# A change to a kernel

A Trainium2 kernel in Tile. Each change is traced through the code before it is run; then its result is given, and at the end why.

## The kernel

This version passes the check below.

~~~python
from collections import defaultdict
from contextlib import ExitStack
import concourse.bass as bass
import concourse.tile as tile
from concourse import mybir
from concourse.masks import make_identity
from concourse._compat import with_exitstack
F32 = mybir.dt.float32
I32 = mybir.dt.int32
AF = mybir.ActivationFunctionType
ALU = mybir.AluOpType
AX = mybir.AxisListType
PSUM = bass.MemoryType.PSUM
DRAM = bass.MemoryType.DRAM
@with_exitstack
def kernel_body(
    ctx: ExitStack,
    tc: tile.TileContext,
    x: bass.AP,
    src: bass.AP,
    mask: bass.AP,
    wqT: bass.AP,
    bq: bass.AP,
    wkT: bass.AP,
    bk: bass.AP,
    wvT: bass.AP,
    bv: bass.AP,
    lut: bass.AP,
    gate_idxT: bass.AP,
    up_idxT: bass.AP,
    down_idxT: bass.AP,
    out: bass.AP,
):
    nc = tc.nc
    P = 128
    B, C, T = x.shape
    HEADS, D = 16, 16
    LUT = lut.shape[0]
    INTER = gate_idxT.shape[1]
    NEG = 1.0e6
    EPS = 1e-5
    QK = 0.25
    NCH = T // P
    NCC = C // P
    NK = B * NCC
    NU = 2 * NK
    NH = T // P
    NO = (INTER + P - 1) // P
    AHEAD = 7
    NSTEP = NCH * NU
    PIECE = INTER // 4
    FIRST = 3
    ctx.enter_context(tc.manual_schedule())
    cpool = ctx.enter_context(tc.tile_pool(name="const", bufs=1))
    wpool = ctx.enter_context(tc.tile_pool(name="ffnw", bufs=1))
    rpool = ctx.enter_context(tc.tile_pool(name="res", bufs=2))
    xpool = ctx.enter_context(tc.tile_pool(name="xT", bufs=3))
    dpool = ctx.enter_context(tc.tile_pool(name="dram", bufs=1, space=DRAM))
    ps_a = ctx.enter_context(tc.tile_pool(name="ps_a", bufs=2, space=PSUM))
    ps_b = ctx.enter_context(tc.tile_pool(name="ps_b", bufs=4, space=PSUM))
    ident = cpool.tile([P, P], F32, tag="ident", name="ident")
    make_identity(nc, ident)
    eps = cpool.tile([P, 1], F32, tag="eps", name="eps")
    nc.vector.memset(eps, EPS)
    lut_b = cpool.tile([P, LUT], F32, tag="lut", name="lut_b")
    lut_x = cpool.tile([P, LUT // 2], I32, tag="lutx", name="lut_x")
    wg = wpool.tile([P, NH, INTER], F32, tag="wg", name="wg")
    wu = wpool.tile([P, NH, INTER], F32, tag="wu", name="wu")
    mcomp = cpool.tile([P, B, 32], F32, tag="mcomp", name="mcomp")
    x2_d = [dpool.tile([P, T], F32, tag=f"x2_{k}", name=f"x2_{k}") for k in range(NK)]
    def row_stats(pool, mv, xt, name):
        st = pool.tile([P, 6], F32, tag="bn", name=f"bn_{name}")
        nc.vector.bn_stats(st, xt)
        nc.vector.bn_aggr(mv, st)
    def row_rstd(mv, rstd, nmr):
        nc.scalar.activation(rstd, mv[:, :, 1], AF.Sqrt, bias=eps)
        nc.vector.reciprocal(rstd, rstd)
        nc.vector.scalar_tensor_tensor(nmr, mv[:, :, 0], -1.0, rstd, ALU.mult, ALU.mult)
    lut_i = lut_b.bitcast(I32)
    def look_up(pool, dst, it, name):
        rows, n = it.shape
        v = nc.vector
        def new(tag):
            return pool.tile([P, n], I32, tag=tag, name=f"{tag}_{name}")[:rows]
        m, ops = [], []
        def low():
            m.append(new("b0"))
            v.tensor_scalar(m[0], it, 31, 31, ALU.logical_shift_left, ALU.arith_shift_right)
        def bit(i):
            m.append(new(f"b{i}"))
            v.tensor_scalar(m[i], it, 1 << i, None, ALU.bitwise_and)
        ops.append(low)
        for i in range(1, 4):
            ops.append(lambda i=i: bit(i))
        d = dst.bitcast(I32)
        got = {}
        def leaf(k, to):
            a, c = lut_x[:rows, k : k + 1], lut_i[:rows, 2 * k : 2 * k + 1]
            v.tensor_scalar(to, m[0], a, c, ALU.bitwise_and, ALU.bitwise_xor)
            got[k] = to
        def join(level, k, k2):
            v.copy_predicated(got[k], m[level], got[k2])
        ops.append(lambda: leaf(0, d))
        ops.append(lambda: leaf(1, new("ta")))
        ops.append(lambda: join(1, 0, 1))
        ops.append(lambda: leaf(2, new("tb")))
        ops.append(lambda: leaf(3, new("ta")))
        ops.append(lambda: join(1, 2, 3))
        ops.append(lambda: join(2, 0, 2))
        ops.append(lambda: leaf(4, new("tb")))
        ops.append(lambda: leaf(5, new("ta")))
        ops.append(lambda: join(1, 4, 5))
        ops.append(lambda: leaf(6, new("tc")))
        ops.append(lambda: leaf(7, new("ta")))
        ops.append(lambda: join(1, 6, 7))
        ops.append(lambda: join(2, 4, 6))
        ops.append(lambda: join(3, 0, 4))
        return ops
    xTs = {}
    mvs = cpool.tile([P, NK, 2], F32, tag="mvs", name="mvs")
    rstds = cpool.tile([P, NK], F32, tag="rstds", name="rstds")
    nmrs = cpool.tile([P, NK], F32, tag="nmrs", name="nmrs")
    x2s, xns = {}, {}
    def load_x2(k):
        x2s[k] = rpool.tile([P, T], F32, tag="x2", name=f"x2t_{k}", bufs=4)
        nc.sync.dma_start(x2s[k], x2_d[k])
        return x2s[k]
    def stats2(k):
        row_stats(rpool, mvs[:, k, :], x2s.pop(k), f"f{k}")
    def rstd2(lo, hi):
        at = slice(4 * lo, 4 * hi)
        row_rstd(mvs[:, at, :], rstds[:, at], nmrs[:, at])
    def norm2(k):
        xns[k] = rpool.tile([P, T], F32, tag="xn2", name=f"xn2_{k}", bufs=2)
        nc.vector.tensor_scalar(
            xns[k], x2s.pop(k), rstds[:, k : k + 1], nmrs[:, k : k + 1], ALU.mult, ALU.add
        )
    def turn2(k):
        n, t = divmod(k, 4)
        if t == 0:
            xTs[n] = xpool.tile([P, NH, 4 * P], F32, tag="xT", name=f"xT_{n}")
        pt = ps_b.tile([P, 512], F32, tag="b", name=f"pt_{k}")
        xn = xns.pop(k)
        for h in range(NH):
            nc.tensor.transpose(pt[:, h * P : (h + 1) * P], xn[:, h * P : (h + 1) * P], ident)
        nc.scalar.copy(xTs[n][:, :, t * P : (t + 1) * P], pt.rearrange("p (h r) -> p h r", r=P))
    with ExitStack() as att:
        ac = att.enter_context(tc.tile_pool(name="att_const", bufs=1))
        p1 = att.enter_context(tc.tile_pool(name="att1", bufs=1))
        p2 = att.enter_context(tc.tile_pool(name="att2", bufs=2))
        pp = att.enter_context(tc.tile_pool(name="att_p", bufs=3))
        lp = att.enter_context(tc.tile_pool(name="lookup", bufs=1))
        wq = ac.tile([P, NCC, C], F32, tag="wq", name="wq")
        wk = ac.tile([P, NCC, C], F32, tag="wk", name="wk")
        wv = ac.tile([P, NCC, C], F32, tag="wv", name="wv")
        bvb = ac.tile([P, C], F32, tag="bvb", name="bvb")
        rows = ac.tile([B * NCH + 2 * NCC, P], F32, tag="rows", name="rows")
        cols = ac.tile([P, B * NCH + 2 * NCC], F32, tag="cols", name="cols")
        bqc = cols[:, B * NCH : B * NCH + NCC]
        bkc = cols[:, B * NCH + NCC : B * NCH + 2 * NCC]
        mrows = ac.tile([P, T], F32, tag="mrows", name="mrows")
        mq16, mk16 = mrows[0:B], mrows[32 : 32 + B]
        ones = mrows[96:104]
        mv1 = ac.tile([P, NK, 2], F32, tag="mv1", name="mv1")
        rstd1 = ac.tile([P, NK], F32, tag="rstd1", name="rstd1")
        nmr1 = ac.tile([P, NK], F32, tag="nmr1", name="nmr1")
        qps = [ac.tile([P, T], F32, tag=f"qp{i}", name=f"qp{i}") for i in range(4)]
        kps = [ac.tile([P, T], F32, tag=f"kp{i}", name=f"kp{i}") for i in range(4)]
        vas = [ac.tile([P, NCH, HEADS, 32], F32, tag=f"va{i}", name=f"va{i}") for i in range(2)]
        qds = [dpool.tile([8, 32, T], F32, tag=f"qd{i}", name=f"qd{i}") for i in range(2)]
        kds = [dpool.tile([8, 32, T], F32, tag=f"kd{i}", name=f"kd{i}") for i in range(2)]
        def times(row, n):
            return row.rearrange("p (o t) -> p o t", o=1).to_broadcast([1, n, T])
        xss = {}
        def load_xs(b):
            for o in range(NCC):
                xss[b, o] = rpool.tile([P, T], F32, tag="x2", name=f"xs_{b}_{o}", bufs=4)
                nc.sync.dma_start(xss[b, o], x[b, o * P : (o + 1) * P, :])
        def stats1(b):
            for o in range(NCC):
                row_stats(p2, mv1[:, b * NCC + o, :], xss.pop((b, o)), f"a{b}_{o}")
        def rstd1_of(lo, hi):
            at = slice(lo * NCC, hi * NCC)
            row_rstd(mv1[:, at, :], rstd1[:, at], nmr1[:, at])
        inp = {}
        def load_b(b):
            xn = p2.tile([P, NCC, T], F32, tag="xn", name=f"xn_{b}")
            nc.sync.dma_start(xn, x[b].rearrange("(o p) t -> p o t", p=P))
            cx = p2.tile([P, NCC, T], F32, tag="ctx", name=f"ctx_{b}")
            nc.sync.dma_start(cx, src[b].rearrange("(o p) t -> p o t", p=P))
            mb = p2.tile([P, T], F32, tag="mb", name=f"mb_{b}")
            nc.sync.dma_start(mb, mask[b, 0].partition_broadcast(P))
            inp[b] = (cx, xn, mb)
        def norm1(b, eng):
            xn = inp[b][1]
            for o in range(NCC):
                i = b * NCC + o
                eng.tensor_scalar(
                    xn[:, o, :], xn[:, o, :], rstd1[:, i : i + 1], nmr1[:, i : i + 1],
                    ALU.mult, ALU.add,
                )
        def set_ones(i):
            t = vas[i].rearrange("p c (h e) d -> p c h e d", e=2)
            for e in range(2):
                nc.gpsimd.memset(t[:, :, :, e, 16 * (1 - e) : 16 * (2 - e)], 1.0)
        cx0 = p2.tile([P, NCC, T], F32, tag="ctx", name="ctx_0")
        xn0 = p2.tile([P, NCC, T], F32, tag="xn", name="xn_0")
        mb0 = p2.tile([P, T], F32, tag="mb", name="mb_0")
        inp[0] = (cx0, xn0, mb0)
        for o in range(NCC):
            nc.sync.dma_start(xn0[:, o, :], x[0, o * P : (o + 1) * P, :])
        nc.scalar.dma_start(wk, wkT.rearrange("(o p) n -> p o n", p=P))
        nc.scalar.dma_start(cx0, src[0].rearrange("(o p) t -> p o t", p=P))
        nc.sync.dma_start(mk16, mask[:, 0, :])
        nc.sync.dma_start(mb0, mask[0, 0].partition_broadcast(P))
        w0 = pp.tile([P, 4, NCC, P], F32, tag="pt", name="w0")
        nc.gpsimd.memset(w0, 0.0)
        nc.gpsimd.memset(ones, 1.0)
        brow = pp.tile([P, P], F32, tag="pt", name="brow")
        nc.vector.memset(brow, 0.0)
        nc.vector.memset(brow[0:64, 16:P:32], NEG / QK)
        for i in range(2):
            nc.vector.memset(brow[64:P, 16 + i : P : 32], 1.0)
        mbk = pp.tile([P, T], F32, tag="pt", name="mbk")
        nc.sync.dma_start(mbk, mask[0, 0].partition_broadcast(P))
        nc.sync.dma_start(wq, wqT.rearrange("(o p) n -> p o n", p=P))
        for i, w in enumerate((bq, bk)):
            for e in range(2):
                at = 64 * i + 32 * e
                nc.gpsimd.dma_start(
                    brow[at : at + 1].rearrange("o (j e d) -> o j e d", e=2, d=D)[:, :, 0],
                    w[0:P].rearrange("(o j e d) -> o j e d", o=1, e=2, d=D)[:, :, e],
                )
        n = B * NCH
        nc.gpsimd.dma_start(rows[0:n], mask.rearrange("b o (c p) -> (b o c) p", p=P))
        for i, w in enumerate((bq, bk)):
            at = n + NCC * i
            nc.gpsimd.dma_start(rows[at : at + NCC], w.rearrange("(o p) -> o p", p=P))
        nc.gpsimd.dma_start(mq16, mask[:, 0, :])
        nc.scalar.dma_start(wv, wvT.rearrange("(o p) n -> p o n", p=P))
        nc.scalar.dma_start(bvb, bv.partition_broadcast(P))
        nc.scalar.dma_start(lut_b, lut.partition_broadcast(P))
        zeros = rpool.tile([P, T], F32, tag="rb", name="zeros", bufs=1)
        nc.gpsimd.memset(zeros, 0.0)
        def fill_rows():
            for i in (1, 0):
                nc.gpsimd.dma_start(kds[i][:, 18:32, :], zeros[0 : 8 * 14])
                nc.gpsimd.dma_start(qds[i][:, 17:32, :], zeros[0 : 8 * 15])
                nc.gpsimd.dma_start(kds[i][:, 17, :], ones)
        def load_mcomp():
            for h in range(8):
                nc.gpsimd.dma_start(
                    mcomp[16 * h : 16 * (h + 1)],
                    mask[:, 0, :].rearrange("b (a f) -> a b f", f=32),
                )
        def pad(i, e):
            w = (wk, wq)[i]
            to = w0[:, 2 * i + e].rearrange("p o (j r) -> p o j r", r=32)[:, :, :, 0:16]
            of = w[:, :, 0:P].rearrange("p o (j e d) -> p o j e d", e=2, d=D)[:, :, :, e]
            if i == 0:
                nc.vector.tensor_copy(to, of)
            else:
                nc.vector.tensor_scalar(to, of, QK, None, ALU.mult)
        def first_tile(which, e):
            i, to, m = (0, kps[e], mbk) if which == "k" else (1, qps[e], mb0)
            ps = ps_b.tile([P, 512], F32, tag="b", name=f"p{which}_first{e}")
            for o in range(NCC):
                nc.tensor.matmul(
                    ps, w0[:, 2 * i + e, o, :], inp[0][i][:, o, :],
                    start=(o == 0), stop=(o == NCC - 1),
                )
            at = 64 * (1 - i) + 32 * e
            nc.vector.scalar_tensor_tensor(to, ps, bcol[:, at : at + 1], m, ALU.add, ALU.mult)
        def warm(n):
            for _ in range(n):
                ps = ps_b.tile([P, 512], F32, tag="b", name="warm")
                nc.tensor.transpose(ps[:, :P], ident, ident)
        warm(60)
        nc.vector.tensor_scalar(mk16, mk16, -1.0, None, ALU.add)
        nc.sync.dma_start(mbk[16:P:32, :], times(mk16[0:1], 4))
        nc.sync.dma_start(mbk[17:P:32, :], ones[0:4])
        for o in range(NCC):
            row_stats(p2, mv1[:, o, :], xn0[:, o, :], f"a0_{o}")
        pad(0, 0)
        rstd1_of(0, 1)
        norm1(0, nc.vector)
        pad(1, 0)
        pc = ps_b.tile([P, 512], F32, tag="b", name="pbrow")
        nc.tensor.transpose(pc[:, :P], brow, ident)
        bcol = pp.tile([P, P], F32, tag="pt", name="bcol")
        nc.vector.tensor_copy(bcol[:, 64:P], pc[:, 64:P])
        nc.vector.tensor_scalar(bcol[:, 0:64], pc[:, 0:64], QK, None, ALU.mult)
        first_tile("k", 0)
        first_tile("q", 0)
        pc = ps_b.tile([P, 512], F32, tag="b", name="pcols")
        n += 2 * NCC
        nc.tensor.transpose(pc[:, :n], rows[:n], ident[:n, :n])
        nc.vector.tensor_copy(cols, pc[:, :n])
        nc.vector.tensor_scalar(bqc, bqc, QK, None, ALU.mult)
        nc.vector.tensor_scalar(mq16, mq16, NEG, None, ALU.mult)
        def lut_diff():
            pairs = lut_i.rearrange("p (k two) -> p two k", two=2)
            nc.vector.tensor_tensor(lut_x, pairs[:, 0], pairs[:, 1], ALU.bitwise_xor)
        nat = {}
        def project(k, which):
            b, oc = divmod(k, NCC)
            cx, xn, mb = inp[b]
            w, src_t = (wk, cx) if which == "k" else (wq, xn)
            ps = ps_b.tile([P, 512], F32, tag="b", name=f"p{which}_{k}")
            for o in range(NCC):
                nc.tensor.matmul(
                    ps, w[:, o, oc * P : (oc + 1) * P], src_t[:, o, :],
                    start=(o == 0), stop=(o == NCC - 1),
                )
            t = p1.tile([P, T], F32, tag=f"nat{which}", name=f"nat{which}_{k}")
            if which == "k":
                nc.scalar.activation(t, ps, AF.Identity, bias=bkc[:, oc : oc + 1])
            else:
                nc.scalar.activation(t, ps, AF.Identity, bias=bqc[:, oc : oc + 1], scale=QK)
            nc.gpsimd.tensor_tensor(t, t, mb, ALU.mult)
            nat[which, k] = t
        def send(k, which):
            b = k // NCC
            d, m16 = (kds, mk16) if which == "k" else (qds, mq16)
            nc.sync.dma_start(d[k % 2][:, 16, :], times(m16[b : b + 1], 8))
            nc.sync.dma_start(d[k % 2][:, 0:16, :], nat.pop((which, k)))
        def fetch(k, e):
            i = 2 * (k % 2) + e
            for d, tiles in ((kds, kps), (qds, qps)):
                nc.sync.dma_start(tiles[i], d[k % 2].rearrange("(j e) r t -> e j r t", e=2)[e])
        def project_v(k, i):
            b, half = divmod(k, 2)
            cx = inp[b][0]
            c = 2 * half + i
            ps = ps_b.tile([P, 512], F32, tag="b", name=f"pv_{b}_{c}")
            for o in range(NCC):
                nc.tensor.matmul(
                    ps[:, :C], cx[:, o, c * P : (c + 1) * P], wv[:, o, :],
                    start=(o == 0), stop=(o == NCC - 1),
                )
            vt = p2.tile([P, C], F32, tag="vt", name=f"vt_{b}_{c}")
            nc.scalar.copy(vt, ps[:, :C])
            nc.gpsimd.tensor_tensor(vt, vt, bvb, ALU.add)
            v4 = vt.rearrange("p (h e d) -> p e h d", e=2, d=D)
            a4 = vas[b % 2][:, c].rearrange("p (h e) d -> p e h d", e=2)
            m = cols[:, b * NCH + c : b * NCH + c + 1]
            for e in range(2):
                nc.gpsimd.tensor_scalar(
                    a4[:, e, :, 16 * e : 16 * e + 16], v4[:, e], m, None, ALU.mult
                )
        nms, pts, us = {}, {}, {}
        def scores(sa, sb):
            ua, ca = divmod(sa, NCH) if sa is not None else (None, None)
            ub, cb = divmod(sb, NCH) if sb is not None else (None, None)
            if ca == 0:
                nms[ua] = p2.tile([P, 4, NCH], F32, tag="nm", name=f"nm_{ua}")
            if sb is not None:
                pts[sb] = pp.tile([P, 4, T], F32, tag="pt", name=f"pt_{ub}_{cb}")
            pairs = []
            for half in range(2):
                pa = None
                pbs = {}
                if sa is not None:
                    pa = ps_a.tile([P, 2, 512], F32, tag="a", name=f"pa_{ua}_{ca}_{half}")
                for jj in range(2):
                    if sa is not None:
                        j = 2 * half + jj
                        at = slice(32 * j, 32 * j + 32)
                        nc.tensor.matmul(
                            pa[:, jj, :], qps[ua % 4][at, ca * P : (ca + 1) * P],
                            kps[ua % 4][at, :], start=True, stop=True,
                        )
                    if sb is not None:
                        j = 2 * (1 - half) + jj
                        at = slice(32 * j, 32 * j + 32)
                        pb = ps_b.tile([P, 512], F32, tag="b", name=f"pb_{ub}_{cb}_{j}")
                        nc.tensor.matmul(
                            pb, kps[ub % 4][at, cb * P : (cb + 1) * P],
                            qps[ub % 4][at, :], start=True, stop=True,
                        )
                        pbs[j] = pb
                pairs.append((half, pa, pbs))
            for half, pa, pbs in pairs:
                if pa is not None:
                    nc.vector.tensor_reduce(
                        nms[ua][:, 2 * half : 2 * half + 2, ca], pa, AX.X, ALU.max, negate=True
                    )
                for j, pb in pbs.items():
                    nc.scalar.activation(pts[sb][:, j, :], pb, AF.Exp)
        def turn_max(u):
            ps = ps_b.tile([P, 512], F32, tag="b", name=f"pmx_{u}")
            nm = nms.pop(u).rearrange("p j c -> p (j c)")
            nc.tensor.transpose(ps[: 4 * NCH, :P], nm, ident)
            mx = p2.tile([4 * NCH, P], F32, tag="mx", name=f"mx_{u}")
            nc.vector.tensor_copy(mx, ps[: 4 * NCH, :P])
            nc.gpsimd.dma_start(qps[u % 4][17 : P : 32, :].rearrange("j (c t) -> j c t", t=P), mx)
        def apply_v(u, half):
            k, e = divmod(u, 2)
            b, oc = divmod(k, NCC)
            ps = ps_b.tile([P, 512], F32, tag="b", name=f"pv_{u}_{half}")
            for i in range(2):
                c = 2 * half + i
                pt = pts.pop(NCH * u + c)
                for j in range(4):
                    nc.tensor.matmul(
                        ps[32 * j : 32 * j + 32, :], vas[b % 2][:, c, 8 * oc + 2 * j + e, :],
                        pt[:, j, :], start=(i == 0), stop=(i == 1),
                    )
            us[u, half] = rpool.tile([P, T], F32, tag=f"us{half}", name=f"us_{u}_{half}", bufs=5 - 4 * half)
            nc.scalar.copy(us[u, half], ps)
        dens, rbs = {}, {}
        def add_halves(u):
            a, b = us[u, 0], us.pop((u, 1))
            nc.gpsimd.tensor_tensor(a, a, b, ALU.add)
        def take_sums(k, e):
            if e == 0:
                dens[k] = rpool.tile([P, 32], F32, tag="den", name=f"den_{k}")
            s = us[2 * k + e, 0][16 * (1 - e) : P : 32, :]
            nc.sync.dma_start(
                dens[k][64 * e : 64 * e + 64, :], s.rearrange("j (a f) -> j a f", f=32)
            )
        def merge(k):
            a, b = us[2 * k, 0], us.pop((2 * k + 1, 0))
            for j in range(4):
                at = slice(32 * j + 16, 32 * j + 32)
                nc.sync.dma_start(a[at, :], b[at, :])
        def invert(k):
            d = dens[k]
            nc.vector.reciprocal(d, d)
            nc.vector.tensor_tensor(d, d, mcomp[:, k // NCC, :], ALU.mult)
        def send_sums(k):
            d = dens.pop(k)
            rd = dpool.tile([8, T], F32, tag=f"rd{k % 2}", name=f"rd_{k}")
            for e in range(2):
                nc.sync.dma_start(
                    rd.rearrange("(j e) t -> e j t", e=2)[e], d[64 * e : 64 * e + 64, :]
                )
            rbs[k] = rd
        def spread_sums(k):
            rb = rpool.tile([P, T], F32, tag="rb", name=f"rb_{k}", bufs=1)
            nc.sync.dma_start(
                rb, rbs[k].rearrange("h (o t) -> h o t", o=1).to_broadcast([8, 16, T])
            )
            b, oc = divmod(k, NCC)
            xr = rpool.tile([P, T], F32, tag="xr", name=f"xr_{k}", bufs=1)
            nc.sync.dma_start(xr, x[b, oc * P : (oc + 1) * P, :])
            rbs[k] = (rb, xr)
        def finish_rows(k):
            rb, xr = rbs.pop(k)
            u = us.pop((2 * k, 0))
            nc.gpsimd.tensor_tensor(rb, u, rb, ALU.mult)
            nc.gpsimd.tensor_tensor(xr, xr, rb, ALU.add)
            nc.sync.dma_start(x2_d[k], xr)
        lumps, after = defaultdict(list), defaultdict(list)
        for u in range(NU):
            lumps[4 * u + 2].append(lambda u=u: apply_v(u, 0))
            lumps[4 * u + 4].append(lambda u=u: apply_v(u, 1))
            after[4 * u + 5].append(lambda u=u: add_halves(u))
        lumps[-7].append(lambda: project(1, "k"))
        lumps[-6].append(lambda: project(1, "q"))
        after[-7].append(lambda: (pad(0, 1), pad(1, 1)))
        lumps[-5].append(lambda: first_tile("k", 1))
        lumps[-4].append(lambda: first_tile("q", 1))
        after[-6].append(lambda: send(1, "k"))
        after[-5].append(lambda: send(1, "q"))
        after[-2].append(lambda: fetch(1, 0))
        lumps[-1].append(lambda: project(2, "k"))
        lumps[0].append(lambda: project(2, "q"))
        after[1] += [lambda: send(2, "k"), lambda: send(2, "q")]
        for k in range(1, NK):
            t = 8 * k
            if k > 2:
                lumps[t - 21].append(lambda k=k: project(k, "q"))
                lumps[t - 17].append(lambda k=k: project(k, "k"))
                after[t - 19].append(lambda k=k: send(k, "q"))
                after[t - 15].append(lambda k=k: send(k, "k"))
            if k > 1:
                after[t - 12].append(lambda k=k: fetch(k, 0))
            after[t - 8].append(lambda k=k: fetch(k, 1))
        for k in range(NK):
            t = 8 * k
            after[t + 7].append(lambda k=k: take_sums(k, 0))
            after[t + 11].append(lambda k=k: (take_sums(k, 1), merge(k)))
            after[t + 13].append(lambda k=k: invert(k))
            after[t + 14].append(lambda k=k: send_sums(k))
            after[t + 17].append(lambda k=k: spread_sums(k))
            after[t + 19].append(lambda k=k: finish_rows(k))
        for u in range(NU):
            lumps[4 * u - 3].append(lambda u=u: turn_max(u))
        lumps[-3].append(lambda: project_v(0, 0))
        lumps[-2] += [lambda: project_v(0, 1), lambda: project_v(1, 0)]
        lumps[-1].append(lambda: project_v(1, 1))
        for k in range(2, NK):
            for i in range(2):
                lumps[8 * k - 15 + 4 * i].append(lambda k=k, i=i: project_v(k, i))
        for b in range(2, B):
            after[16 * b - 31].append(lambda b=b: load_b(b))
            after[16 * b - 25].append(lambda b=b: norm1(b, nc.gpsimd))
        stats_at = {1: -2, 2: 1, 3: 2, 4: 4, 5: 5}
        for b in range(6, B):
            stats_at[b] = 3 * (b - 6) + 9
        for b in range(1, B):
            if b > 2:
                after[stats_at[b] - 3].append(lambda b=b: load_xs(b))
            after[stats_at[b]].append(lambda b=b: stats1(b))
        for lo, hi in ((1, 2), (2, 6), (6, B)):
            after[stats_at[hi - 1]].append(lambda lo=lo, hi=hi: rstd1_of(lo, hi))
        after[-8] += [fill_rows, lambda: (load_xs(1), load_b(1), load_piece(lp, 0))]
        after[-7].append(lambda: set_ones(0))
        after[-4].append(lambda: set_ones(1))
        after[-2].append(lambda: norm1(1, nc.gpsimd))
        after[-2].append(lambda: load_xs(2))
        after[2].append(load_mcomp)
        after[-1].append(lut_diff)
        pieces = [
            (w, idx, h, k)
            for k in range(4)
            for w, idx in ((wg, gate_idxT), (wu, up_idxT))
            for h in range(NH)
        ]
        EARLY = 24
        its = {}
        def load_piece(pool, i):
            w, idx, h, k = pieces[i]
            it = pool.tile([P, PIECE], I32, tag="idx", name=f"idx_{i}", bufs=2)
            nc.sync.dma_start(it, idx[h * P : (h + 1) * P, k * PIECE : (k + 1) * PIECE])
            its[i] = it
        def lookups(pool, lo, hi):
            if lo not in its:
                load_piece(pool, lo)
            for i in range(lo, hi):
                w, idx, h, k = pieces[i]
                ops = look_up(pool, w[:, h, k * PIECE : (k + 1) * PIECE], its.pop(i), f"{i}")
                if i + 1 < hi:
                    load_piece(pool, i + 1)
                for op in ops:
                    op()
                    yield
        early = lookups(lp, 0, EARLY)
        busy = {s for s in stats_at.values()} | {4 * u - 3 for u in range(NU)}
        NT = 4 * FIRST
        turns = NSTEP - 2 * NT
        for i in range(NT):
            after[turns - 5 - 3 * (NT - i)].append(lambda i=i: load_x2(i))
            after[turns - 3 - 3 * (NT - i)].append(lambda i=i: stats2(i))
            busy.add(turns - 3 - 3 * (NT - i))
            after[turns - 3 + 2 * i].append(lambda i=i: load_x2(i))
            after[turns + 2 * i].append(lambda i=i: norm2(i))
            lumps[turns + 1 + 2 * i].append(lambda i=i: turn2(i))
        after[turns - 4].append(lambda: rstd2(0, FIRST))
        for s in range(min(min(after), min(lumps)), NSTEP + 2):
            sa = s + AHEAD if 0 <= s + AHEAD < NSTEP else None
            sb = s if 0 <= s < NSTEP else None
            if sa is not None or sb is not None:
                scores(sa, sb)
            for fn in lumps.pop(s, ()):
                fn()
            for fn in after.pop(s, ()):
                fn()
            if s >= 0:
                n = 0 if s in stats_at.values() else 1 if s in busy else 2
                for _ in range(n + (3 if sa is None else 0)):
                    next(early, None)
        for _ in early:
            pass
        for s in sorted(lumps):
            for fn in lumps[s]:
                fn()
        last = []
        for s in sorted(after):
            last += after[s]
    with ExitStack() as ffn:
        wd_pool = ffn.enter_context(tc.tile_pool(name="wd", bufs=1))
        lp = ffn.enter_context(tc.tile_pool(name="lookup2", bufs=1))
        f1 = ffn.enter_context(tc.tile_pool(name="ffn1", bufs=1))
        wd = wd_pool.tile([P, NO, T], F32, tag="wd", name="wd")
        nblocks = NK // 4
        def rows_of(o):
            return min(P, INTER - o * P)
        def lookups_d():
            for o in range(NO):
                rows = rows_of(o)
                it = lp.tile([P, T], I32, tag="idx", name=f"idx_d{o}", bufs=2)
                nc.sync.dma_start(it[:rows], down_idxT[o * P : o * P + rows, :])
                for op in look_up(lp, wd[:rows, o, :], it[:rows], f"d{o}"):
                    op()
                    yield
        hts = {n: [] for n in range(nblocks)}
        def gate_up(n, o):
            rows = rows_of(o)
            at = slice(o * P, o * P + rows)
            ps = ps_a.tile([P, 2, 512], F32, tag="a", name=f"pgu_{n}_{o}")
            for i, w in enumerate((wg, wu)):
                for h in range(NH):
                    nc.tensor.matmul(
                        ps[:rows, i, :], w[:, h, at], xTs[n][:, h, :],
                        start=(h == 0), stop=(h == NH - 1),
                    )
            sg = rpool.tile([P, 4 * P], F32, tag="us0", name=f"sg_{n}_{o}", bufs=5)
            nc.scalar.activation(sg[:rows], ps[:rows, 0, :], AF.Silu)
            ht = f1.tile([P, 4 * P], F32, tag="ht", name=f"ht_{n}_{o}", bufs=FIRST * NO + 1)
            nc.vector.tensor_tensor(ht[:rows], sg[:rows], ps[:rows, 1, :], ALU.mult)
            hts[n].append((ht, rows))
        def down(n):
            hs = hts.pop(n)
            for t in range(4):
                xr = load_x2(4 * n + t)
                po = ps_b.tile([P, 512], F32, tag="b", name=f"po_{n}_{t}")
                for o, (ht, rows) in enumerate(hs):
                    nc.tensor.matmul(
                        po, ht[:rows, t * P : (t + 1) * P], wd[:rows, o, :],
                        start=(o == 0), stop=(o == NO - 1),
                    )
                ob = rpool.tile([P, T], F32, tag=("rb", "xr")[t % 2], name=f"ob_{n}_{t}", bufs=1)
                nc.vector.tensor_tensor(ob, po, xr, ALU.add)
                b, o = divmod(4 * n + t, NCC)
                nc.sync.dma_start(out[b, o * P : (o + 1) * P, :], ob)
        def preparing(n):
            k = 4 * n
            def at(i):
                if n >= nblocks:
                    return
                if i == 0:
                    for t in range(4):
                        load_x2(k + t)
                elif i == 1:
                    for t in range(4):
                        stats2(k + t)
                    rstd2(n, n + 1)
                    load_x2(k)
                elif i <= 9:
                    t = (i - 2) // 2
                    if i % 2:
                        turn2(k + t)
                    else:
                        norm2(k + t)
                        if t < 3:
                            load_x2(k + t + 1)
            return at
        late = lookups(lp, EARLY, len(pieces))
        late_d = lookups_d()
        def fill(n):
            for _ in range(n):
                if next(late, 1) == 1:
                    next(late_d, None)
        for o in range(NO):
            for n in range(FIRST):
                gate_up(n, o)
                if (o, n) == (0, 0):
                    for fn in last:
                        fn()
                fill(11)
        for _ in late:
            pass
        for _ in late_d:
            pass
        for n in range(FIRST):
            xTs.pop(n)
        prep = preparing(FIRST)
        for n in range(FIRST):
            down(n)
            for i in range(4 * n, 4 * n + 4):
                prep(i)
        for n in range(FIRST, nblocks):
            prep = preparing(n + 1)
            for o in range(NO):
                gate_up(n, o)
                prep(o)
            xTs.pop(n)
            down(n)
_INS = [
    ("x", False),
    ("ctx_2048", False),
    ("mask_Bx1x2048_fk1", False),
    ("L0_xattn_Wq", True),
    ("L0_xattn_bq", False),
    ("L0_xattn_Wk", True),
    ("L0_xattn_bk", False),
    ("L0_xattn_Wv", True),
    ("L0_xattn_bv", False),
    ("L0_ffn_lut", False),
    ("L0_ffn_gate_idx", True),
    ("L0_ffn_up_idx", True),
    ("L0_ffn_down_idx", True),
]
_OUTS = [((16, 256, 512), "float32")]
def kernel(**inputs):
    import numpy as _np
    import concourse.bacc as _bacc
    import concourse.tile as _tile
    from concourse import mybir as _mybir
    from concourse.bass_utils import run_bass_kernel_spmd as _run
    nc = _bacc.Bacc("TRN2", target_bir_lowering=False, num_devices=1)
    arrays, args = {}, []
    for name, turned in _INS:
        a = _np.asarray(inputs[name])
        a = _np.ascontiguousarray(a.T if turned else a)
        arrays[f"in_{name}_dram"] = a
        args.append(
            nc.dram_tensor(
                f"in_{name}_dram", a.shape, _mybir.dt.from_np(a.dtype), kind="ExternalInput"
            ).ap()
        )
    for i, (shape, dtype) in enumerate(_OUTS):
        dt = _mybir.dt.from_np(_np.dtype(dtype))
        args.append(nc.dram_tensor(f"out_{i}_dram", shape, dt, kind="ExternalOutput").ap())
    with _tile.TileContext(nc) as tc:
        kernel_body(tc, *args)
    r = _run(nc, [arrays], core_ids=[0])
    return r.results[0]["out_0_dram"]
~~~

## The check

Each version is built for the chip and then run in the instruction-level simulator with its race detector on. The run must end, and the outputs must be finite and agree with the reference within bounds. A version can fail by a data race, a semaphore race, a deadlock, NaN or inf, wrong values, a read of memory that it has not written, or a refusal by the build. The simulator fills memory that was never written with NaN and refuses most reads of bytes that still belong to an earlier tile. Tile gives a tile its slot at its first write; tiles of one tag take their slots in the order in which the code first writes them, while other ready work may be reordered; a deadlock over slots is found when the kernel is built. The race detector takes semaphore waits and drains, with what follows from them, as order. Queue order serves between TensorE's matmuls and transposes, except in the row-tile case below; on another engine it does not order a compute instruction's write after an earlier compute instruction's read, whatever the distance. It also counts as data races, when nothing orders them, two engines on one PSUM bank and 32-partition quadrant, reads included; two matmuls from different row tiles of one tiling mode into one bank and quadrant; and two Pool instructions in which different Q7 cores both read or both write the same 16 partitions, the cores being counted from each operand's start partition. A wait on an engine's compute instruction covers its earlier compute instructions. Most reads of SBUF or PSUM bytes last written under another tensor's name are refused, padding included.

## Change 1, to the kernel above

~~~diff
--- before.py
+++ after.py
@@ -81,7 +81,7 @@
         rows, n = it.shape
         v = nc.vector
         def new(tag):
-            return pool.tile([P, n], I32, tag=tag, name=f"{tag}_{name}")[:rows]
+            return pool.tile([P, PIECE], I32, tag=tag, name=f"{tag}_{name}")[:rows, :n]
         m, ops = [], []
         def low():
             m.append(new("b0"))
@@ -121,6 +121,7 @@
     rstds = cpool.tile([P, NK], F32, tag="rstds", name="rstds")
     nmrs = cpool.tile([P, NK], F32, tag="nmrs", name="nmrs")
     x2s, xns = {}, {}
+    x3pool = []
     def load_x2(k):
         x2s[k] = rpool.tile([P, T], F32, tag="x2", name=f"x2t_{k}", bufs=4)
         nc.sync.dma_start(x2s[k], x2_d[k])
@@ -138,8 +139,12 @@
     def turn2(k):
         n, t = divmod(k, 4)
         if t == 0:
-            xTs[n] = xpool.tile([P, NH, 4 * P], F32, tag="xT", name=f"xT_{n}")
-        pt = ps_b.tile([P, 512], F32, tag="b", name=f"pt_{k}")
+            pool = xpool if n % 4 < FIRST else x3pool[0]
+            xTs[n] = pool.tile([P, NH, 4 * P], F32, tag="xT", name=f"xT_{n}")
+        if n < FIRST:
+            pt = ps_b.tile([P, 512], F32, tag="b", name=f"pt_{k}")
+        else:
+            pt = ps_a.tile([P, 2, 512], F32, tag="a", name=f"pt_{k}")[:, 0, :]
         xn = xns.pop(k)
         for h in range(NH):
             nc.tensor.transpose(pt[:, h * P : (h + 1) * P], xn[:, h * P : (h + 1) * P], ident)
@@ -504,7 +509,7 @@
                 after[stats_at[b] - 3].append(lambda b=b: load_xs(b))
             after[stats_at[b]].append(lambda b=b: stats1(b))
         for lo, hi in ((1, 2), (2, 6), (6, B)):
-            after[stats_at[hi - 1]].append(lambda lo=lo, hi=hi: rstd1_of(lo, hi))
+            after[stats_at[hi - 1] + (lo > 1)].append(lambda lo=lo, hi=hi: rstd1_of(lo, hi))
         after[-8] += [fill_rows, lambda: (load_xs(1), load_b(1), load_piece(lp, 0))]
         after[-7].append(lambda: set_ones(0))
         after[-4].append(lambda: set_ones(1))
@@ -518,7 +523,7 @@
             for w, idx in ((wg, gate_idxT), (wu, up_idxT))
             for h in range(NH)
         ]
-        EARLY = 24
+        EARLY = 22
         its = {}
         def load_piece(pool, i):
             w, idx, h, k = pieces[i]
@@ -540,14 +545,17 @@
         busy = {s for s in stats_at.values()} | {4 * u - 3 for u in range(NU)}
         NT = 4 * FIRST
         turns = NSTEP - 2 * NT
+        for i in range(16):
+            after[turns - 9 - 3 * (16 - i)].append(lambda i=i: load_x2(i))
+            after[turns - 5 - 3 * (16 - i)].append(lambda i=i: stats2(i))
+            busy.add(turns - 5 - 3 * (16 - i))
         for i in range(NT):
-            after[turns - 5 - 3 * (NT - i)].append(lambda i=i: load_x2(i))
-            after[turns - 3 - 3 * (NT - i)].append(lambda i=i: stats2(i))
-            busy.add(turns - 3 - 3 * (NT - i))
             after[turns - 3 + 2 * i].append(lambda i=i: load_x2(i))
             after[turns + 2 * i].append(lambda i=i: norm2(i))
             lumps[turns + 1 + 2 * i].append(lambda i=i: turn2(i))
-        after[turns - 4].append(lambda: rstd2(0, FIRST))
+        after[turns - 6].append(lambda: rstd2(0, 4))
+        for i in range(2):
+            after[NSTEP - 3 + 2 * i].append(lambda i=i: load_x2(NT + i))
         for s in range(min(min(after), min(lumps)), NSTEP + 2):
             sa = s + AHEAD if 0 <= s + AHEAD < NSTEP else None
             sb = s if 0 <= s < NSTEP else None
@@ -558,7 +566,7 @@
             for fn in after.pop(s, ()):
                 fn()
             if s >= 0:
-                n = 0 if s in stats_at.values() else 1 if s in busy else 2
+                n = 0 if s in stats_at.values() else 1 if s in busy or s > turns - 54 else 2
                 for _ in range(n + (3 if sa is None else 0)):
                     next(early, None)
         for _ in early:
@@ -571,21 +579,66 @@
             last += after[s]
     with ExitStack() as ffn:
         wd_pool = ffn.enter_context(tc.tile_pool(name="wd", bufs=1))
-        lp = ffn.enter_context(tc.tile_pool(name="lookup2", bufs=1))
-        f1 = ffn.enter_context(tc.tile_pool(name="ffn1", bufs=1))
+        xep = ffn.enter_context(tc.tile_pool(name="xe", bufs=2))
+        x3pool.append(ffn.enter_context(tc.tile_pool(name="xT3", bufs=1)))
+        first = ffn.enter_context(ExitStack())
+        sp = first.enter_context(tc.tile_pool(name="ffns", bufs=1))
+        lp = first.enter_context(tc.tile_pool(name="lookup2", bufs=1))
+        f1 = first.enter_context(tc.tile_pool(name="ffn1", bufs=4))
         wd = wd_pool.tile([P, NO, T], F32, tag="wd", name="wd")
+        sw = sp.tile([P, 3, 2, INTER], F32, tag="sw", name="sw")
         nblocks = NK // 4
+        hds = [dpool.tile([NO, P, 4 * P], F32, tag=f"h{n}", name=f"h_{n}") for n in range(nblocks)]
+        v = nc.vector
         def rows_of(o):
             return min(P, INTER - o * P)
+        def store_h(n, o, ht, rows):
+            nc.sync.dma_start(hds[n][o, :rows, :], ht[:rows])
+        a11, a12 = wg[:, 0:2], wg[:, 2:4]
+        a21, a22 = wu[:, 0:2], wu[:, 2:4]
+        def combine_w(lo, hi):
+            at = slice(lo, hi)
+            s1, s2, s4 = (sw[:, i, :, at] for i in range(3))
+            yield v.tensor_tensor(s1, a21[:, :, at], a22[:, :, at], ALU.add)
+            yield v.tensor_tensor(s2, s1, a11[:, :, at], ALU.subtract)
+            yield v.tensor_tensor(a21[:, :, at], a11[:, :, at], a21[:, :, at], ALU.subtract)
+            yield v.tensor_tensor(s4, a12[:, :, at], s2, ALU.subtract)
+        xes = {}
+        def combine_x(p):
+            x1, x2 = xTs[2 * p], xTs[2 * p + 1]
+            b11, b21, b12, b22 = x1[:, 0:2], x1[:, 2:4], x2[:, 0:2], x2[:, 2:4]
+            xe = xes[p] = xep.tile([P, 3, 2, 4 * P], F32, tag="xe", name=f"xe_{p}")
+            yield v.tensor_tensor(xe[:, 0], b22, b12, ALU.subtract)
+            yield v.tensor_tensor(b12, b12, b11, ALU.subtract)
+            yield v.tensor_tensor(xe[:, 1], b22, b12, ALU.subtract)
+            yield v.tensor_tensor(xe[:, 2], b21, xe[:, 1], ALU.subtract)
         def lookups_d():
+            half = T // 2
             for o in range(NO):
                 rows = rows_of(o)
-                it = lp.tile([P, T], I32, tag="idx", name=f"idx_d{o}", bufs=2)
-                nc.sync.dma_start(it[:rows], down_idxT[o * P : o * P + rows, :])
-                for op in look_up(lp, wd[:rows, o, :], it[:rows], f"d{o}"):
-                    op()
-                    yield
-        hts = {n: [] for n in range(nblocks)}
+                for i in range(2):
+                    at = slice(i * half, (i + 1) * half)
+                    it = lp.tile([P, PIECE], I32, tag="idx", name=f"idx_d{o}_{i}", bufs=2)
+                    it = it[:rows, :half]
+                    nc.sync.dma_start(it, down_idxT[o * P : o * P + rows, at])
+                    for op in look_up(lp, wd[:rows, o, at], it, f"d{o}_{i}"):
+                        op()
+                        yield
+        def between():
+            yield from combine_w(P, 3 * P)
+            yield from combine_w(3 * P, 5 * P)
+            yield from lookups(lp, EARLY, 24)
+            yield from combine_w(5 * P, 8 * P)
+            ready.add(5)
+            yield from lookups(lp, 24, len(pieces))
+            yield from combine_w(8 * P, INTER)
+            ready.add(8)
+            yield from lookups_d()
+        ready = set()
+        todo = between()
+        def fill(n):
+            for _ in range(n):
+                next(todo, None)
         def gate_up(n, o):
             rows = rows_of(o)
             at = slice(o * P, o * P + rows)
@@ -598,75 +651,151 @@
                     )
             sg = rpool.tile([P, 4 * P], F32, tag="us0", name=f"sg_{n}_{o}", bufs=5)
             nc.scalar.activation(sg[:rows], ps[:rows, 0, :], AF.Silu)
-            ht = f1.tile([P, 4 * P], F32, tag="ht", name=f"ht_{n}_{o}", bufs=FIRST * NO + 1)
-            nc.vector.tensor_tensor(ht[:rows], sg[:rows], ps[:rows, 1, :], ALU.mult)
-            hts[n].append((ht, rows))
+            ht = f1.tile([P, 4 * P], F32, tag="ht", name=f"ht_{n}_{o}")
+            v.tensor_tensor(ht[:rows], sg[:rows], ps[:rows, 1, :], ALU.mult)
+            store_h(n, o, ht, rows)
+        def unit(p, o, hooks):
+            rows = rows_of(o)
+            at = slice(o * P, o * P + rows)
+            x1, x2, xe = xTs[2 * p], xTs[2 * p + 1], xes[p]
+            b11, b21, b22, t1 = x1[:, 0:2], x1[:, 2:4], x2[:, 2:4], x2[:, 0:2]
+            def product(i, a, b):
+                ps = ps_b.tile([P, 512], F32, tag="b", name=f"p{i}_{p}_{o}")[:rows]
+                for h in range(2):
+                    nc.tensor.matmul(ps, a[:, h, at], b[:, h, :], start=h == 0, stop=h == 1)
+                return ps
+            def add(to, ps, other):
+                v.tensor_tensor(to, ps, other, ALU.add)
+            p1 = rpool.tile([P, 4 * P], F32, tag="us1", name=f"p1_{p}_{o}", bufs=1)[:rows]
+            nc.scalar.copy(p1, product(1, a11, b11))
+            w = rpool.tile([P, 4 * P], F32, tag="us0", name=f"w_{p}_{o}", bufs=5)[:rows]
+            add(w, product(6, sw[:, 1], xe[:, 1]), p1)
+            hooks[0]()
+            fill(2)
+            sg = rpool.tile([P, 4 * P], F32, tag="rb", name=f"sg_{p}_{o}", bufs=1)[:rows]
+            add(sg, product(2, a12, b21), p1)
+            nc.scalar.activation(sg, sg, AF.Silu)
+            fill(3)
+            r = rpool.tile([P, 4 * P], F32, tag="us0", name=f"r_{p}_{o}", bufs=5)[:rows]
+            add(r, product(7, a21, xe[:, 0]), w)
+            hooks[1]()
+            fill(2)
+            p5 = product(5, sw[:, 0], t1)
+            add(w, p5, w)
+            hb = f1.tile([P, 4 * P], F32, tag="ht", name=f"hb_{p}_{o}")[:rows]
+            add(hb, p5, r)
+            fill(2)
+            ha = f1.tile([P, 4 * P], F32, tag="ht", name=f"ha_{p}_{o}")[:rows]
+            add(ha, product(4, a22, xe[:, 2]), r)
+            nc.gpsimd.tensor_tensor(ha, ha, sg, ALU.mult)
+            store_h(2 * p, o, ha, rows)
+            hooks[2]()
+            fill(2)
+            add(w, product(3, sw[:, 2], b22), w)
+            nc.scalar.activation(w, w, AF.Silu)
+            nc.gpsimd.tensor_tensor(hb, hb, w, ALU.mult)
+            store_h(2 * p + 1, o, hb, rows)
+            fill(3)
+        order = [(p, o) for o in range(1, 8) for p in range(2)]
+        order += [(p, o) for p in range(2) for o in range(8, NO)]
+        order += [(p, o) for p in range(2, 4) for o in range(NO)]
+        hooks = defaultdict(list)
+        def turn_blocks(n, at):
+            k = 4 * n
+            def step(i):
+                if i:
+                    turn2(k + i - 1)
+                if i < 8:
+                    norm2(k + i)
+                if i + 3 < 8:
+                    load_x2(k + i + 3)
+                if i == 8:
+                    for _ in combine_x(n // 2):
+                        pass
+            for i in range(3):
+                hooks[at - 1, 2].append(lambda i=i: load_x2(k + i))
+            for i in range(9):
+                hooks[at + i // 3, i % 3].append(lambda i=i: step(i))
+        turn_blocks(4, order.index((1, 8)))
+        turn_blocks(6, order.index((2, 2)))
+        for i in range(8):
+            k = 4 * 4 + 2 * i
+            hooks[i, 0].append(lambda k=k: (load_x2(k), load_x2(k + 1)))
+            hooks[i + 1, 0].insert(0, lambda k=k: (stats2(k), stats2(k + 1)))
+        hooks[9, 1].append(lambda: rstd2(4, nblocks))
+        norm2(4 * FIRST)
+        norm2(4 * FIRST + 1)
+        load_x2(4 * FIRST + 2)
+        load_x2(4 * FIRST + 3)
+        gate_up(0, 0)
+        for fn in last:
+            fn()
+        turn2(4 * FIRST)
+        turn2(4 * FIRST + 1)
+        norm2(4 * FIRST + 2)
+        norm2(4 * FIRST + 3)
+        gate_up(1, 0)
+        turn2(4 * FIRST + 2)
+        turn2(4 * FIRST + 3)
+        for _ in combine_x(0):
+            pass
+        fill(8)
+        gate_up(2, 0)
+        fill(10)
+        gate_up(3, 0)
+        for _ in combine_x(1):
+            pass
+        fill(2)
+        def run(fns):
+            for fn in fns:
+                fn()
+        hs = {}
+        for i, (p, o) in enumerate(order):
+            if p < 2 and o in (5, 8):
+                while o not in ready:
+                    fill(1)
+            if (p, o) == (3, 2):
+                parts = [xpool.tile([P, NH, 4 * P], F32, tag="xT", name=f"h0_{j}") for j in range(2)]
+                parts.append(xep.tile([P, 3, 2, 4 * P], F32, tag="xe", name="h0_2")
+                             .rearrange("p a b t -> p (a b) t"))
+                hs[0] = []
+                for j, part in enumerate(parts):
+                    for q in range(4 * j, min(4 * j + 4, NO)):
+                        hs[0].append(part[:, q - 4 * j, :])
+                for j, part in enumerate(parts[:2]):
+                    nc.sync.dma_start(part, hds[0][4 * j : 4 * j + 4].rearrange("o p t -> p o t"))
+                nc.sync.dma_start(parts[2][:, 0:2], hds[0][8:10].rearrange("o p t -> p o t"))
+                rows = rows_of(NO - 1)
+                nc.sync.dma_start(parts[2][:rows, 2, :], hds[0][NO - 1, :rows, :])
+            unit(p, o, [lambda i=i, j=j: run(hooks.pop((i, j), ())) for j in range(3)])
+        for _ in todo:
+            pass
+        first.close()
+        hp = ffn.enter_context(tc.tile_pool(name="ffnh", bufs=2))
+        def load_h(n):
+            h = hp.tile([P, NO, 4 * P], F32, tag="h", name=f"h_{n}")
+            rows = rows_of(NO - 1)
+            nc.sync.dma_start(h[:, 0 : NO - 1, :], hds[n][0 : NO - 1].rearrange("o p t -> p o t"))
+            nc.sync.dma_start(h[:rows, NO - 1, :], hds[n][NO - 1, :rows, :])
+            hs[n] = [h[:, o, :] for o in range(NO)]
         def down(n):
-            hs = hts.pop(n)
+            xrs = [load_x2(4 * n + t) for t in range(4)]
+            if n + 1 < nblocks:
+                load_h(n + 1)
             for t in range(4):
-                xr = load_x2(4 * n + t)
                 po = ps_b.tile([P, 512], F32, tag="b", name=f"po_{n}_{t}")
-                for o, (ht, rows) in enumerate(hs):
+                for o in range(NO):
+                    rows = rows_of(o)
                     nc.tensor.matmul(
-                        po, ht[:rows, t * P : (t + 1) * P], wd[:rows, o, :],
+                        po, hs[n][o][:rows, t * P : (t + 1) * P], wd[:rows, o, :],
                         start=(o == 0), stop=(o == NO - 1),
                     )
                 ob = rpool.tile([P, T], F32, tag=("rb", "xr")[t % 2], name=f"ob_{n}_{t}", bufs=1)
-                nc.vector.tensor_tensor(ob, po, xr, ALU.add)
+                v.tensor_tensor(ob, po, xrs[t], ALU.add)
                 b, o = divmod(4 * n + t, NCC)
                 nc.sync.dma_start(out[b, o * P : (o + 1) * P, :], ob)
-        def preparing(n):
-            k = 4 * n
-            def at(i):
-                if n >= nblocks:
-                    return
-                if i == 0:
-                    for t in range(4):
-                        load_x2(k + t)
-                elif i == 1:
-                    for t in range(4):
-                        stats2(k + t)
-                    rstd2(n, n + 1)
-                    load_x2(k)
-                elif i <= 9:
-                    t = (i - 2) // 2
-                    if i % 2:
-                        turn2(k + t)
-                    else:
-                        norm2(k + t)
-                        if t < 3:
-                            load_x2(k + t + 1)
-            return at
-        late = lookups(lp, EARLY, len(pieces))
-        late_d = lookups_d()
-        def fill(n):
-            for _ in range(n):
-                if next(late, 1) == 1:
-                    next(late_d, None)
-        for o in range(NO):
-            for n in range(FIRST):
-                gate_up(n, o)
-                if (o, n) == (0, 0):
-                    for fn in last:
-                        fn()
-                fill(11)
-        for _ in late:
-            pass
-        for _ in late_d:
-            pass
-        for n in range(FIRST):
-            xTs.pop(n)
-        prep = preparing(FIRST)
-        for n in range(FIRST):
-            down(n)
-            for i in range(4 * n, 4 * n + 4):
-                prep(i)
-        for n in range(FIRST, nblocks):
-            prep = preparing(n + 1)
-            for o in range(NO):
-                gate_up(n, o)
-                prep(o)
-            xTs.pop(n)
+            hs.pop(n)
+        for n in range(nblocks):
             down(n)
 _INS = [
     ("x", False),
~~~

### Trace

1. Hunks in order.
   - `look_up.new`: scratch tiles become `[P, PIECE]`, sliced `[:rows, :n]`.
   - `x3pool` and `turn2`: blocks with `n % 4 == 3` take `xT` from another pool; for `n >= FIRST` the transposes go to a `ps_a` half.
   - `rstd1_of` runs one step later when `lo > 1`.
   - `EARLY` becomes 22.
   - Statistics now cover 16 tiles; `rstd2(0, 4)` is at `turns - 6`, and `load_x2(12)` and `load_x2(13)` come near the end.
   - The early-lookup rate is lowered.
   - New pools `xe`, `xT3`, `ffns`; a new tile `sw [P, 3, 2, INTER]`; DRAM tiles `h0` to `h7`.
   - `combine_w`, `combine_x`, `lookups_d` in halves, and the `between` generator.
   - `gate_up` stores to DRAM; `unit` does seven products; `order` and `hooks` drive it; `load_h` and `down` follow.

2. Sizes. x is (16, 256, 512), so P=128, NCH=4, NCC=2, NK=32, NU=64, NSTEP=256, NT=12, turns=232, nblocks=8. The code addresses `hds[0][8:10]` and then `NO - 1` as the next chunk, so NO=11 and INTER lies above 1280 and up to 1408. PIECE is therefore at least 320, and `half` = 256 fits into it.

3. Statistics. For i=0, `load_x2` is at 232-9-48=175 and `stats2` at 179. For i=15 they are at 220 and 224, and `rstd2(0, 4)` is at 226, covering columns 0 to 15. Is `x2_d[15]` written by 220? `finish_rows(15)` is at 139. The reloads for i=0 to 11 run from 229 to 251, each followed three steps later by `norm2`, and 12 and 13 load at 253 and 255. Two or three live tiles fit the four `x2` buffers.

4. `rstd1_of(2, 6)` moves to after[6], and `stats1(5)` at step 5 precedes it. The first `norm1` that needs it is `norm1(2)` at 16*2-25=7, still later. For (6, 16) the stats end at 3*9+9=39 and the call is at 40; `norm1(6)` is at 71. Closed.

5. Algebra of `unit`. With S1=A21+A22, S2=S1-A11, S3=A11-A21, S4=A12-S2 and T1=B12-B11, T2=B22-T1, T3=B22-B12, the code puts S1, S2, S4 in `sw`, S3 into `a21` and T1 into `b12`. `xe[:, 2]` is B21-T2, the negated T4.
   - P1+P2 gives gate block one.
   - `w`=P1+P6, `r`=w+P7, then `w`+=P5 and P3 is added: gate block two.
   - `hb`=P5+r is up block two, and `ha`=r+A22(B21-T2) is up block one.
   - Each source is read before it is overwritten within `combine_w` and `combine_x`. The identities hold.

6. Does the in-place change of `wu` or `x2` spoil `gate_up`? `gate_up(n, 0)` reads columns 0:128 for n=0 to 3, and `combine_w` begins at P. `combine_x(0)` follows `gate_up(1, 0)`, and `combine_x(1)` follows `gate_up(3, 0)`. These uses see raw operands.

7. Lookups against combines. With `EARLY` = 22, pieces of k=0 and k=1 are complete, so columns below 2*PIECE, at least 640 = 5P, are ready before `combine_w(3 * P, 5 * P)`. Pieces 22 and 23 finish k=2 before `combine_w(5 * P, 8 * P)`; that needs 3*PIECE >= 1024. INTER's exact value is not printed, so nothing is claimed from it. The `ready` guard forces 5 before o=5 and 8 before o=8.

8. Which columns of `sw` are written? The only calls are `combine_w(P, 3 * P)`, `combine_w(3 * P, 5 * P)`, `combine_w(5 * P, 8 * P)` and `combine_w(8 * P, INTER)`. Their union is 128 to INTER. Is there any other writer of `sw`, or a call for 0 to P? After `gate_up(3, 0)` the code runs `combine_x(1)`, `fill(2)`, then the loop over `order`; `fill` only advances `between`. None of these touches `sw[..., 0:128]`.

9. Which columns are read? `order` begins with o=1 to 7 for p=0, 1 (indices 0 to 13), then o=8 to 10 for each (14 to 19); none uses o=0. Then `[(p, o) for p in range(2, 4) for o in range(NO)]` starts with (2, 0) at index 20. There `at = slice(0, 128)`, and `product(6, sw[:, 1], xe[:, 1])` feeds `sw[:, 1, h, 0:128]` to TensorE as the stationary operand. These bytes have no writer under the name `sw`. `product(5, sw[:, 0], t1)` and `product(3, sw[:, 2], b22)` repeat this, and `product(7, a21, ...)` would use raw A21 instead of S3.

10. Could index 20 be skipped or fed otherwise? The loop calls `unit(p, o, ...)` for every entry, with no case for o=0. `gate_up` is called only for n=0 to 3, so blocks 4 to 7 at o=0 come only through these units. The read happens on every schedule.

11. Remaining slots. `turn_blocks(4, 17)` takes the `xT` slots of blocks 0 and 1; block 0's last unit is index 16, but block 5 turns within 18 to 19, also after index 16. `xe_2` follows `xe_0`. `turn_blocks(6, 22)` takes block 2's slot and `xT3`, last used at index 19. `h0_0`, `h0_1`, `h0_2` follow blocks 4, 5 and `xe_2`, last used at (2, 10). No slot cycle appears.

12. Engines. Each `add` has one PSUM input and one SBUF input on VectorE, as the PSUM page of the Trainium skill requires; the GpSimd multiplies take SBUF only. PSUM stays at 2*2+4 = 8 banks. Pools in `ffn` follow the closing of `att`, so `sw` lies on memory earlier used or never written; the SBUF total cannot be formed without INTER and LUT.

13. Weighing. The slots, algebra and statistics hold. The certain fault is at unit (2, 0): three matmul operands in columns 0:128 of `sw` have no write before them. This is forecast to stop the run as a read of memory never written or still holding an earlier tile's data, ahead of any NaN reaching the output.

Verdict before the run: it reads memory that it has not written, or goes out of bounds (chance of passing: 4 in 100).

### Result

The version read memory that it had not written, or went out of bounds.

~~~text
RuntimeError: Attempt to read data for sbuf tensor sw_10548 (id: 1209) accessed memory that's potentially conflicting with
  - mb_15_8724 (line 196, id: 989)
~~~

## Trying a fix

Steps 8 and 9 found it: `sw_10548` is `sw`, and some bytes of its columns 0:128 still belong to `mb_15_8724`, an attention mask tile. `between` must combine columns 0 to P after `gate_up(3, 0)` and before unit (2, 0), which also turns `a21` into S3 there.

~~~diff
--- before.py
+++ after.py
@@ -633,4 +633,5 @@
             yield from lookups(lp, 24, len(pieces))
             yield from combine_w(8 * P, INTER)
+            yield from combine_w(0, P)
             ready.add(8)
             yield from lookups_d()
~~~

The `fill` calls before `gate_up(3, 0)` advance `between` by 18 steps: eight combines and ten lookup operations, so raw columns survive for all four `gate_up` calls. `ready.add(8)` now follows the new combine, and the guard at (0, 8), index 14, forces it before index 20. No tile or space is added. A race or a wrong value hidden behind the stopped read remains the main risk; the algebra and slot order make a pass likely. Chance of passing: 88 in 100.

The patched version passed the check.

The pass confirms that columns 0:128 of `sw` were the one gap the check stopped at; the patched version was not run on a chip. It cures the fault by supplying the missing operands, and gives up no part of the change. Placed before `ready.add(8)`, the call puts four operations first needed at index 20 under the guard at (0, 8). By the code that guard only makes the order certain: `ready.add(8)` is reached in the 211th step of `between`, and the `fill` calls before index 14 already make 20 + 14 * 14 = 216 steps. The S3 columns were not tested alone.

## Why change 1 failed

The rule comes from the check: most reads of SBUF or PSUM bytes last written under another tensor's name are refused. Before the change `gate_up` fed `wg` and `wu` directly to TensorE for every block and every o, so no derived copy of the weights had to cover the same columns.

By the code a chip would be harmed too: stale attention bytes would serve as weights for blocks 4 to 7 (not run).

The trace in hindsight. The forecast before the first run was right, and by the real cause: step 8's union of ranges, joined to step 9's first use of o = 0, decided it.

Step 4 is false in "the stats end at 3*9+9=39 and the call is at 40": 3*9+9 is 36, so the call is at 37. Its closing stands, as `norm1(6)` is at 71.

Step 9's second fault, raw A21 in `product(7, a21, ...)`, is absent from the patched version, since the added call rewrites those columns as well. Step 7 left 3*PIECE >= 1024 open because INTER is not printed; the patched version keeps that order of calls and passes. Step 12's SBUF total was not formed; the build accepted it. The message confirms step 12's reuse of earlier memory.

To carry over. When a change precomputes combined operands over column ranges because some units take another path, take the union of the ranges written and compare it with the columns read by every later loop, including those that start again at index 0.
